# Tidying of the one-off first-tile work: ortho squares on the scalar queue, residual and nibble-build calls on the vector queue, and a wrapped load line

A Trainium2 kernel in raw Bass, reviewed for correctness before it was run.

## The reference

~~~python
import numpy as np
import jax
import jax.numpy as jnp
def _softmax(x, axis=-1):
    return jax.nn.softmax(x, axis=axis)
def _gelu(x):
    return jax.nn.gelu(x, approximate=True)
def _silu(x):
    return jax.nn.silu(x)
def _sigmoid(x):
    return jax.nn.sigmoid(x)
def _layernorm(x, axis=-1, eps=1e-05):
    m = jnp.mean(x, axis=axis, keepdims=True)
    v = jnp.var(x, axis=axis, keepdims=True)
    return (x - m) / jnp.sqrt(v + eps)
def _scatter_add(tgt, idx, src, axis=0):
    return tgt.at[idx].add(src)
def _segment_sum(src, seg, n):
    return jax.ops.segment_sum(src, seg, n)
kernel_name = 'mk_early_fusion_embed_d1_tok_img4096_r4_28623c'
def setup_inputs(seed: int=0):
    np.random.seed(seed)
    _w = jnp.asarray
    def _rec_inputs():
        import jax
        import jax.numpy as jnp
        _rk = jax.random.key(seed)
        x = -0.00348982 + 0.707501 * jax.random.normal(jax.random.fold_in(_rk, 1), (8, 128, 64, 2), jnp.float32)
        x_txt = jax.random.randint(jax.random.fold_in(_rk, 51), (8, 512), 0, 64, jnp.int32)
        return (x, x_txt)
    x, x_txt = _rec_inputs()
    def _L0_tok_setup():
        import jax, jax.numpy as jnp
        import numpy as np
        H, N, S, CH, LEN = (128, 64, 128, 1, 1024)
        def _s4d_kernel(log_dt, C, B, inv_A_real, A_imag, L):
            dt = jnp.exp(log_dt)
            Cc = C[..., 0] + 1j * C[..., 1]
            Bc = B[..., 0] + 1j * B[..., 1]
            A = -jnp.exp(inv_A_real) + 1j * A_imag
            rep = H // A.shape[0]
            A = jnp.tile(A, (rep, 1))
            Bc = jnp.tile(Bc, (rep, 1))
            dtA = A * dt[:, None]
            Cc = Bc[None, :, :] * Cc
            Cc = Cc * (jnp.exp(dtA) - 1.0) / A
            ell = jnp.arange(L, dtype=jnp.float32)
            V = jnp.exp(dtA[:, :, None] * ell)
            K = 2.0 * jnp.einsum('chn,hnl->chl', Cc, V).real
            return K.astype(jnp.float32)
        key = jax.random.key(seed)
        k1, k2 = jax.random.split(key, 2)
        log_dt = jax.random.uniform(k1, (H,), minval=float(np.log(0.001)), maxval=float(np.log(0.1))).astype(jnp.float32)
        inv_A_real = jnp.full((S, N), float(np.log(0.5)), dtype=jnp.float32)
        A_imag = jnp.tile((np.pi * jnp.arange(N, dtype=jnp.float32))[None, :], (S, 1))
        B = jnp.stack([jnp.ones((S, N), jnp.float32), jnp.zeros((S, N), jnp.float32)], axis=-1)
        C = (jax.random.normal(k2, (CH, H, N, 2)) * 0.5 ** 0.5).astype(jnp.float32)
        return {'log_dt': log_dt, 'C': C, 'B': B, 'inv_A_real': inv_A_real, 'A_imag': A_imag, 'L': LEN}
    _L0_tok_all = _L0_tok_setup()
    _L0_tok_in = {k: v for k, v in _L0_tok_all.items() if k in ('log_dt', 'B', 'inv_A_real', 'A_imag')}
    del _L0_tok_all
    def _L0_txt_setup():
        import jax, jax.numpy as jnp
        import numpy as np
        VOCAB = 64
        HDC_DIM = 1024
        DECAY = 0.95
        B, T = (8, 512)
        def _encode_trigrams(char_codebook, idx):
            chars = char_codebook[idx]
            chars_m1 = jnp.roll(chars, 1, axis=1).at[:, 0, :].set(0.0)
            chars_m2 = jnp.roll(chars, 2, axis=1).at[:, :2, :].set(0.0)
            trigrams = chars * jnp.roll(chars_m1, 1, axis=-1) * jnp.roll(chars_m2, 2, axis=-1)
            return 0.7 * trigrams + 0.3 * chars
        def _decay_matrix(T, dtype):
            i = jnp.arange(T)
            diffs = (i[:, None] - i[None, :]).astype(dtype)
            m = jnp.where(diffs >= 0, jnp.asarray(DECAY, dtype) ** diffs, 0.0)
            return m / jnp.sum(m, axis=-1, keepdims=True)
        key = jax.random.key(seed)
        k_cb, k_idx = jax.random.split(key)
        cb = jnp.sign(jax.random.normal(k_cb, (VOCAB, HDC_DIM), dtype=jnp.float32))
        cb = jnp.where(cb == 0, 1.0, cb)
        idx = jax.random.randint(k_idx, (B, T), 0, VOCAB)
        return {'char_codebook': cb, 'idx': idx}
    _L0_txt_all = _L0_txt_setup()
    _L0_txt_in = {k: v for k, v in _L0_txt_all.items() if k in ('char_codebook',)}
    del _L0_txt_all
    def _L0_attn_setup():
        import jax, jax.numpy as jnp
        import numpy as np
        BLOCK_H = 32
        BLOCK_W = 32
        N_FEAT = 1024
        K_FEAT = 1024
        key = jax.random.key(seed)
        k1, k2, k3 = jax.random.split(key, 3)
        data = jax.random.normal(k1, (4, 256, K_FEAT), dtype=jnp.float32)
        weight = jax.random.normal(k2, (N_FEAT, K_FEAT), dtype=jnp.float32) * 0.02
        nb, kb = (N_FEAT // BLOCK_H, K_FEAT // BLOCK_W)
        block_pattern = jax.random.randint(k3, (nb, kb), 0, 2, dtype=jnp.int32)
        mask = jnp.repeat(jnp.repeat(block_pattern, BLOCK_H, axis=0), BLOCK_W, axis=1)
        return {'data': data, 'weight': weight, 'mask': mask}
    _L0_attn_all = _L0_attn_setup()
    _L0_attn_in = {k: v for k, v in _L0_attn_all.items() if k in ('weight', 'mask')}
    del _L0_attn_all
    def _L0_ffn_setup():
        import jax, jax.numpy as jnp
        import numpy as np
        B, S = (4, 512)
        IN, OUT = (1024, 1024)
        SPARSITY = 0.05
        ALPHA = 1.0
        def _dequant(base_packed, scales):
            low = base_packed & 15
            high = base_packed >> 4 & 15
            offs = jnp.stack([low, high], axis=-1).reshape(base_packed.shape[0], -1)
            return (offs.astype(jnp.float32) - 8.0) * scales
        key = jax.random.key(seed)
        k1, k2, k3, k4, k5 = jax.random.split(key, 5)
        x = jax.random.normal(k1, (B, S, IN), dtype=jnp.float32)
        base_packed = jax.random.randint(k2, (OUT, IN // 2), 0, 64, dtype=jnp.int32)
        scales = jax.random.uniform(k3, (OUT, 1), dtype=jnp.float32, minval=0.001, maxval=0.02)
        mask = jax.random.bernoulli(k4, SPARSITY, (OUT, IN))
        w_ortho = jax.random.normal(k5, (OUT, IN), dtype=jnp.float32) * 0.01 * mask
        return {'x': x, 'base_packed': base_packed, 'scales': scales, 'w_ortho': w_ortho}
    _L0_ffn_all = _L0_ffn_setup()
    _L0_ffn_in = {k: v for k, v in _L0_ffn_all.items() if k in ('base_packed', 'scales', 'w_ortho')}
    del _L0_ffn_all
    return {'x': x, 'x_txt': x_txt, 'L0_tok_log_dt': _L0_tok_in['log_dt'], 'L0_tok_B': _L0_tok_in['B'], 'L0_tok_inv_A_real': _L0_tok_in['inv_A_real'], 'L0_tok_A_imag': _L0_tok_in['A_imag'], 'L0_txt_char_codebook': _L0_txt_in['char_codebook'], 'L0_attn_weight': _L0_attn_in['weight'], 'L0_attn_mask': _L0_attn_in['mask'], 'L0_ffn_base_packed': _L0_ffn_in['base_packed'], 'L0_ffn_scales': _L0_ffn_in['scales'], 'L0_ffn_w_ortho': _L0_ffn_in['w_ortho']}
def reference(x, x_txt, L0_tok_log_dt, L0_tok_B, L0_tok_inv_A_real, L0_tok_A_imag, L0_txt_char_codebook, L0_attn_weight, L0_attn_mask, L0_ffn_base_packed, L0_ffn_scales, L0_ffn_w_ortho):
    import jax
    import jax.numpy as jnp
    def _L0_tok_ref(log_dt, C, B, inv_A_real, A_imag, L):
        import jax, jax.numpy as jnp
        import numpy as np
        H, N, S, CH, LEN = (128, 64, 128, 1, 1024)
        def _s4d_kernel(log_dt, C, B, inv_A_real, A_imag, L):
            dt = jnp.exp(log_dt)
            Cc = C[..., 0] + 1j * C[..., 1]
            Bc = B[..., 0] + 1j * B[..., 1]
            A = -jnp.exp(inv_A_real) + 1j * A_imag
            rep = H // A.shape[0]
            A = jnp.tile(A, (rep, 1))
            Bc = jnp.tile(Bc, (rep, 1))
            dtA = A * dt[:, None]
            Cc = Bc[None, :, :] * Cc
            Cc = Cc * (jnp.exp(dtA) - 1.0) / A
            ell = jnp.arange(L, dtype=jnp.float32)
            V = jnp.exp(dtA[:, :, None] * ell)
            K = 2.0 * jnp.einsum('chn,hnl->chl', Cc, V).real
            return K.astype(jnp.float32)
        return _s4d_kernel(log_dt, C, B, inv_A_real, A_imag, L)
    def _L0_txt_ref(char_codebook, idx):
        import jax, jax.numpy as jnp
        import numpy as np
        VOCAB = 64
        HDC_DIM = 1024
        DECAY = 0.95
        B, T = (8, 512)
        def _encode_trigrams(char_codebook, idx):
            chars = char_codebook[idx]
            chars_m1 = jnp.roll(chars, 1, axis=1).at[:, 0, :].set(0.0)
            chars_m2 = jnp.roll(chars, 2, axis=1).at[:, :2, :].set(0.0)
            trigrams = chars * jnp.roll(chars_m1, 1, axis=-1) * jnp.roll(chars_m2, 2, axis=-1)
            return 0.7 * trigrams + 0.3 * chars
        def _decay_matrix(T, dtype):
            i = jnp.arange(T)
            diffs = (i[:, None] - i[None, :]).astype(dtype)
            m = jnp.where(diffs >= 0, jnp.asarray(DECAY, dtype) ** diffs, 0.0)
            return m / jnp.sum(m, axis=-1, keepdims=True)
        hdc = _encode_trigrams(char_codebook, idx)
        M = _decay_matrix(hdc.shape[1], hdc.dtype)
        return jnp.einsum('ts,bsd->btd', M, hdc)
    def _L0_attn_ref(data, weight, mask):
        import jax, jax.numpy as jnp
        import numpy as np
        BLOCK_H = 32
        BLOCK_W = 32
        N_FEAT = 1024
        K_FEAT = 1024
        N, K = weight.shape
        nb, kb = (N // BLOCK_H, K // BLOCK_W)
        block_mask = mask.reshape(nb, BLOCK_H, kb, BLOCK_W).astype(jnp.float32).sum(axis=(1, 3)) > 0
        elem_mask = jnp.repeat(jnp.repeat(block_mask, BLOCK_H, axis=0), BLOCK_W, axis=1)
        w_masked = weight * elem_mask.astype(weight.dtype)
        out = jnp.einsum('bsk,nk->bsn', data, w_masked)
        return out
    def _L0_ffn_ref(x, base_packed, scales, w_ortho):
        import jax, jax.numpy as jnp
        import numpy as np
        B, S = (4, 512)
        IN, OUT = (1024, 1024)
        SPARSITY = 0.05
        ALPHA = 1.0
        def _dequant(base_packed, scales):
            low = base_packed & 15
            high = base_packed >> 4 & 15
            offs = jnp.stack([low, high], axis=-1).reshape(base_packed.shape[0], -1)
            return (offs.astype(jnp.float32) - 8.0) * scales
        w = _dequant(base_packed, scales) + ALPHA * w_ortho
        return jnp.einsum('bsi,oi->bso', x, w)
    h = _L0_tok_ref(L0_tok_log_dt, x, L0_tok_B, L0_tok_inv_A_real, L0_tok_A_imag, 1024)
    h = jnp.concatenate([h, _L0_txt_ref(L0_txt_char_codebook, x_txt)], axis=1)
    h = h + _L0_attn_ref(_layernorm(h, axis=-1), L0_attn_weight, L0_attn_mask)
    h = h + _L0_ffn_ref(_layernorm(h, axis=-1), L0_ffn_base_packed, L0_ffn_scales, L0_ffn_w_ortho)
    return h
_drawn_inputs = setup_inputs
def setup_inputs(seed=0):
    import zlib
    import numpy as np
    out = dict(_drawn_inputs(seed))
    spreads = {'L0_tok_inv_A_real': (-0.6931471824645996, 0.2)}
    factors = {}
    for name, (base, spread) in spreads.items():
        noise = np.random.default_rng([zlib.crc32(name.encode()), seed]).standard_normal(out[name].shape)
        drawn = base * np.exp(spread * noise) if base else spread * noise
        out[name] = jnp.asarray(drawn.astype(out[name].dtype))
    for name, factor in factors.items():
        out[name] = (out[name] * factor).astype(out[name].dtype)
    return out
~~~

## The kernel before

This version passed the check below.

Parts that the change does not touch are left out, as marked.

~~~python
from contextlib import ExitStack
import concourse.bass as bass
from concourse import mybir
ALU = mybir.AluOpType
ACT = mybir.ActivationFunctionType
AX = mybir.AxisListType
F32 = mybir.dt.float32
F16 = mybir.dt.float16
I32 = mybir.dt.int32
P = 128
EPS = 1e-5
DECAY = 0.95
TOP = float(2 ** 15)
ZS = 1024.0
EXPONENT = 0x7F800000
MAGIC = 12582912.0
LOG2E = 1.4426950408889634
LN2_HI, LN2_LO = 0.693359375, -2.12194440e-4
INV_2PI = 0.15915494309189535
PI2_A = 6.28125
PI2_B = round((6.283185307179586 - PI2_A) * 2 ** 21) / 2 ** 21
PI2_C = 6.283185307179586 - PI2_A - PI2_B
PI_DOWN = 3.1415925
RSQRT = 1597463007.0 + 14 * 2.0 ** 23
EXP_POLY = [1 / 5040, 1 / 720, 1 / 120, 1 / 24, 1 / 6, 0.5, 1.0, 1.0]
def fusion_kernel(nc, x, x_txt, log_dt, B, inv_A_real, A_imag, codebook, weight, mask,
                  packed, scales, ortho, out):
    CH, H, N, _ = x.shape
    NB, T = x_txt.shape
    V, D = codebook.shape
    KT = D // P
    HD = D // 2
    TILES = T // P
    CW = 2 * P
    H2 = H // 2
    HG = 8
    GROUPS = H2 // HG
    LOGS = 10
    CONSTS = 12
    LA = 7
    assert D == 1024 and V == 64 and 2 * V == P and N == 64 and H == P
    assert TILES == 4 and CH % 4 == 0 and GROUPS == NB == 8
    with ExitStack() as ctx:
        def sb(name, shape, dt):
            return ctx.enter_context(nc.sbuf_tensor(name, shape, dt))
        def ps(name, shape, dt):
            return ctx.enter_context(nc.psum_tensor(name, shape, dt))
        def sem(name):
            return ctx.enter_context(nc.semaphore(name))
# ... lines 50 to 93 left out
        U = sb("U", [P, HG, 2, P], F32)
        Ut = sb("Ut", [P, HG, 2, P // 2], F32)
        Y = sb("Y", [P, HG, 2, KT, CH], F32)
        Yb = sb("Yb", [P, HG, 2, 2, KT * CH], F32)
        C = sb("C", [P, CH, 2, H2], F32)
# ... lines 99 to 111 left out
        sig = z
        w2hi_i = w2[0][:, :, :].rearrange("p a b -> p (a b)").bitcast(I32)
        w2lo_i = w2[1][:, :, :].rearrange("p a b -> p (a b)").bitcast(I32)
        MB = 3
# ... lines 116 to 124 left out
        NT = LOGS * H2
        uf = U[:, :, :, :].rearrange("p a b c -> p (a b c)")
        yf = Yb[:, :, :, :, :].rearrange("p a b c d -> p (a b c d)")
        tmp = [uf[:, n * NT:(n + 1) * NT] for n in range(3)] + [yf[:, n * NT:(n + 1) * NT] for n in range(3)]
        ld_cb, ld_pk, ld_sc, ld_tok, ld_x = (sem(n) for n in ("ld_cb", "ld_pk", "ld_sc", "ld_tok", "ld_x"))
        ld_w = [sem(f"ld_w{r}") for r in range(KT)]
        ld_mk = [sem(f"ld_mk{n}") for n in range(MB)]
# ... lines 132 to 163 left out
        LNS, LN_VAR, LN_OUT = 8, 3, 8
# ... lines 165 to 168 left out
        def after(eng, s, count):
            if not isinstance(count, int) or count > 0:
                eng.wait_ge(s, count)
        NBT = NB + CH // TILES
        def text_batch(g):
            return not isinstance(g, int) or g < NB
        def makes(g, j):
            if not isinstance(g, int):
                return "text"
            q = 2 * g + j // 2 + 1
            return "text" if q < 2 * NB else "token" if q < 2 * NBT else None
        def group_of(g, j):
            if isinstance(g, int) and g >= NB - 1:
                return NB - 1 if (g, j) == (NB - 1, 1) else None
            return g if j == 3 else None
# ... lines 184 to 187 left out
                for j in range(TILES):
                    tile(g, j)
            for g in range(NB - 1, NBT):
                for j in range(TILES):
                    tile(g, j)
        def columns(par, d):
            return s32[par][:, d if par == 0 else d % 4, :]
        def turn_bank(l, m):
            return (psT if m % 4 < 2 else (psB, psA)[l])[:, m % 2, :]
        block = ctx.enter_context(nc.Block())
        @block.sync
        def _(sp):
            def load_idx(g, par):
                if isinstance(g, int):
                    row = x_txt[g:g + 1, 0:CW] if par == 0 else x_txt[g:g + 1, CW - 2:T]
                else:
                    row = x_txt[bass.ds(g, 1), 0:CW] if par == 0 else x_txt[bass.ds(g, 1), CW - 2:T]
                sp.dma_start(idx[par][:, :], row.broadcast_to([P, row.shape[1]])).then_inc(ld_idx[par], 16)
            def turn_h(par, half):
                part = slice(4 * half, 4 * half + 4)
                for rows, cols in zip(h_rows, (s_hi[par], s_lo[par])):
                    sp.dma_start_transpose(out=rows[:, part, :, :].rearrange("p a b c -> p (a b) c"),
                                           in_=cols[:, part, :].rearrange("p a b -> p (a b)"))\
                        .then_inc(h_turned[half], 16)
            def turn_z(i, z_cols):
                sp.wait_ge(zlo_ready, i + 1)
                sp.sem_inc(turn_allowed, 1)
                if z_cols is not z_last:
                    after(sp, l2_done, 2 * i)
                    sp.sem_inc(turn_allowed, 1)
                for cols, rows in zip(z_cols, z_rows):
                    sp.dma_start_transpose(out=cols[:, :, :], in_=rows).then_inc(z_turned, 16)
            def load_w1(r):
                after(sp, mask_summed, r - MB + 1)
                sp.dma_start(mk[r % MB], mask[r * P:(r + 1) * P, :]).then_inc(ld_mk[r % MB], 16)
                sp.dma_start(w1_nat[:, r, :], weight[r * P:(r + 1) * P, :]).then_inc(ld_w[r], 16)
            for half in range(2):
                sp.dma_start(cb_nat[half * V:(half + 1) * V, :], codebook).then_inc(ld_cb, 16)
            load_idx(0, 0)
            load_idx(0, 1)
            load_w1(0)
            for n, v in enumerate((inv_A_real, A_imag)):
                sp.dma_start(ai_nat[:, n * P:(n + 1) * P].rearrange("h (a n) -> h a n", a=2),
                             v.rearrange("(a h) n -> h a n", a=2)).then_inc(ld_tok, 16)
            sp.dma_start(b_nat[:, 0:2 * P].rearrange("h (a n) -> h a n", a=2),
                         B.rearrange("(a h) n r -> h a (n r)", a=2)).then_inc(ld_tok, 16)
            for hh in range(2):
                sp.dma_start(ein[hh * N:(hh + 1) * N, 0, :],
                             log_dt[hh * H2:(hh + 1) * H2].rearrange("(a h) -> a h", a=1).broadcast_to([N, H2]))\
                    .then_inc(ld_tok, 16)
                sp.dma_start(x_nat.rearrange("p (c q) -> p c q", c=CH)[:, :, hh * P:(hh + 1) * P],
                             x[:, hh * H2:(hh + 1) * H2, :, :].rearrange("c h n r -> h c (n r)"))\
                    .then_inc(ld_x, 16)
            sp.dma_start(sc[:, :], scales.rearrange("(r p) a -> p (r a)", p=P),
                         allow_slow_non_contiguous=True).then_inc(ld_sc, 16)
            for r in range(1, KT):
                load_w1(r)
            sp.dma_start(w2hi_i.rearrange("p (r k) -> p r k", r=KT), packed.rearrange("(r p) k -> p r k", p=P)).then_inc(ld_pk, 16)
            def load_ortho(r):
                sp.dma_start(w2_nat(r), ortho[r * P:(r + 1) * P, :]).then_inc(ld_or[r], 16)
            for r in range(2):
                load_ortho(r)
            for half in range(2):
                sp.wait_ge(lo_ready, 4 * half + 4)
                turn_h(0, half)
            for r in range(2, KT):
                if r in (2, 6):
                    sp.wait_ge(w_turned[0], KT if r == 2 else 2 * KT)
                load_ortho(r)
            def text_out(g, j):
                rows = slice(H + j * P, H + (j + 1) * P)
                return out[g, rows, :] if isinstance(g, int) else \
                    out[bass.ds(g, 1), rows, :].rearrange("a p d -> (a p) d")
            def store(g, j):
                i = TILES * g + j
                sp.wait_ge(out_ready, 2 * i + 2)
                dst = out[TILES * (g - NB) + j, 0:H, :] if isinstance(g, int) and g >= NB else text_out(g, j)
                sp.dma_start(dst, hrow[j][:, :]).then_inc(stored[j], 16)
            def tile(g, j):
                i, q = TILES * g + j, 2 * g + j // 2
                if not (isinstance(g, int) and g == 0 and j == 0):
                    turn_z(i - 1, (z_hi, z_lo))
                if j % 2 == 0 and (not isinstance(g, int) or g < NB - 1):
                    sp.wait_ge(hot_ready, 2 * g + j // 2 + 1)
                    load_idx(g + 1, j // 2)
                if j >= 2:
                    store(g, j - 2)
                elif not isinstance(g, int) or g > 0:
                    store(g - 1, j + 2)
                if j % 2 == 1 and makes(g, j) is not None:
                    sp.wait_ge(hrow_ready, i + 1)
                    for half in range(2):
                        sp.wait_ge(lo_ready, KT * (q + 1) + 4 * half + 4)
                        sp.sem_inc(turn_allowed, 1)
                        turn_h((j // 2 + 1) % 2, half)
            whole(sp, tile)
            turn_z(TILES * NBT - 1, z_last)
            store(NBT - 1, 2)
            for h in range(2):
                half = slice(h * HD, (h + 1) * HD)
                sp.wait_ge(out_ready, 2 * (TILES * NBT - 1) + h + 1)
                sp.dma_start(out[CH - 1, 0:H, half], hrow[3][:, half]).then_inc(stored[3], 16)
            for j in range(TILES):
                sp.wait_ge(stored[j], 16 * (NBT + j // 3))
        @block.tensor
        def _(pe):
            def spread_sum(n, cols, bank):
                pe.wait_ge(cols_ready, n)
                pe.matmul(bank[:, 0, 0:KT], ones[:, :], cols, start=True, stop=True).then_inc(sum_spread, 1)
            def gather(q, d, par):
                n = KT * q + d
                if d == 0:
                    pe.wait_ge(hot_ready, q + 1)
                after(pe, prod_ready, n)
                pe.matmul(psG[:, 0, 0:CW], cb[:, 1 + d * P:1 + (d + 1) * P], hot[par][:, 1:CW + 1],
# ... lines 303 to 317 left out
            def layer1(q, i, j, h):
                after(pe, h1_ready, 2 * (i - 1) + h + 1)
                for k in range(KT):
                    if j % 2 == 0 and h == 0:
                        pe.wait_ge(hi_ready, KT * q + k + 1)
                        pe.wait_ge(lo_ready, KT * q + k + 1)
# ... lines 324 to 415 left out
                    if m in (7, 11):
                        slot(2 + m // 11)
                return step
            def tile(g, j):
                i, q, kind = TILES * g + j, 2 * g + j // 2, makes(g, j)
                def slot(s):
                    if kind == "text":
                        gather(q + 1, 4 * (j % 2) + s, (j // 2 + 1) % 2)
                first, w2_turns = (isinstance(g, int) and (g, j) == (0, n) for n in range(2))
                second = not (first or w2_turns)
                slot(0)
                if first:
                    layer1(0, 1, 1, 0)
                elif second:
                    layer1(q, i, j, 0)
                if w2_turns:
                    spread_sum(1, sq8[:, :], psT)
                slot(1)
                if first:
                    layer1(0, 1, 1, 1)
                elif second:
                    layer1(q, i, j, 1)
                if isinstance(g, int) and (g, j) == (NB - 1, 2):
                    spread_sum(2, kmax[:, :], psT)
                if w2_turns:
                    pe.wait_ge(w_scaled[1], 1)
                    pe.wait_ge(z_turned, 32)
                    turn_weights(1, w2_nat, before_w2(slot), lambda h, k: product2(h, k, (z_hi, z_lo)))
                else:
                    slot(2)
                if second:
                    layer2(i - 1, 0, (z_hi, z_lo))
                group = group_of(g, j)
                if not w2_turns:
                    slot(3)
                if second:
                    layer2(i - 1, 1, (z_hi, z_lo))
                if group is not None:
                    token_group(group)
            whole(pe, tile)
            last = TILES * NBT - 1
            layer2(last, 0, z_last)
            layer2(last, 1, z_last)
        @block.scalar
        def _(act):
            def gathered(n):
                act.wait_ge(c12_done, n + 1)
                after(act, prod_ready, n)
                act.activation(c1s[:, :], psG[:, 0, 0:CW], ACT.Identity, scale=cs[:, 8:9]).then_inc(c1_ready, 1)
            def high(n, par, d, made, m):
                act.wait_ge(made, m + 1)
                act.activation(s_hi[par][:, d, :], columns(par, d), ACT.Copy).then_inc(hi_ready, 1)
            def ortho_square(r):
                act.wait_ge(ld_or[r], 16)
                after(act, w2_squared, r)
                act.activation(junk, w2_nat(r), ACT.Square, accum_out=squares[:, 1, r:r + 1])\
                    .then_inc(w2_squared, 1)
            PREPARE = {0: (6, 7)}
            def weights_high_part(l, w, m):
                half, k = m // KT, m % KT
                act.wait_ge(w_turned[l], m + 1)
                if l == 1 and 4 <= k and half == 0:
                    act.wait_ge(w2_built, k + 1)
                act.activation(w[0][:, k, half * HD:(half + 1) * HD], turn_bank(l, m), ACT.Identity,
                               scale=ws[l][:, 1:2]).then_inc(w_hi[l], 1)
            def rows_high(g, q, j, i, col):
                for half in range(2):
                    act.wait_ge(h_turned[half], 32 * (q + 1))
                after(act, stored[j], 16 * g)
                act.activation(hrow[j].rearrange("p (a b) -> p a b", a=KT), h_rows[0][:, :, j % 2, :], ACT.Identity,
                               scale=rowscale[:, col:col + 1]).then_inc(hhi_ready, 1)
            def std(l, i):
                act.wait_ge(ln_step[l], LNS * i + LN_VAR)
                act.activation(ln[l][:, 5:6], mv[l][:, 1:2], ACT.Sqrt, bias=eps[:, :])\
                    .then_inc(std_ready[l], 1)
            act.wait_ge(cb_scaled, 1)
            act.activation(cb[:, 2:D + 2], cb_nat[:, :], ACT.Identity, scale=cs[:, 3:4]).then_inc(cb_hi, 1)
            act.activation(cb[:, 0:2], cb_nat[:, D - 2:D], ACT.Identity, scale=cs[:, 3:4]).then_inc(cb_hi, 1)
            act.wait_ge(trigram_scaled, 1)
            gathered(0)
            act.wait_ge(tok_turned, 1)
            act.activation(ein[:, 1, :], psT[:, 0, 0:H2], ACT.Copy)
            act.activation(prm[:, :, :].rearrange("p a b -> p (a b)"), psT[:, 0, H2:4 * H2], ACT.Copy)\
                .then_inc(tok_taken, 1)
            for half in range(2):
                act.wait_ge(tok_turned, 2 + half)
                act.activation(C[:, half * 4:(half + 1) * 4, :, :].rearrange("p a b c -> p (a b c)"),
                               (psT if half == 0 else psB)[:, 1, :], ACT.Copy).then_inc(tok_taken, 1)
            for r in range(KT):
                high(r, 0, r, scanned, r)
                if r < KT - 1:
                    gathered(r + 1)
                act.wait_ge(masked, r + 1)
                act.activation(junk, w1_nat[:, r, :], ACT.Square, accum_out=squares[:, 0, r:r + 1])\
                    .then_inc(w1_squared, 1)
                act.wait_ge(mean_ready, r + 1)
                act.wait_ge(w1_squared, r + 1)
                act.activation(w1_nat[:, r, :], w1_nat[:, r, :], ACT.Identity, bias=nmean[:, r:r + 1])\
                    .then_inc(centred, 1)
            act.wait_ge(w_scaled[0], 1)
            for m in range(2 * KT):
                if m == 5:
                    rows_high(0, 0, 0, 0, 0)
                elif m == 8:
                    ortho_square(0)
                elif m == 11:
                    std(0, 0)
                elif m == 13:
                    ortho_square(1)
                weights_high_part(0, w1, m)
            for r in range(2, 6):
                ortho_square(r)
            def tile(g, j):
                i, q, kind = TILES * g + j, 2 * g + j // 2, makes(g, j)
                text, par = text_batch(g), (j // 2 + 1) % 2
                col = j if text else TILES
                def slot_in(s):
                    d = 4 * (j % 2) + s
                    if kind == "text":
                        gathered(KT * (q + 1) + d)
                    elif kind == "token":
                        c = 2 * (q + 1 - 2 * NB)
                        act.wait_ge(tok_scaled, 1)
                        act.wait_ge(l1_done, 2 * i)
                        act.wait_ge(lo_ready, KT * (q + 1) + d - 3)
                        act.activation(columns(par, d), tok[:, d, c:c + 2, :].rearrange("p a b -> p (a b)"),
                                       ACT.Identity, scale=ks[:, 1:2]).then_inc(tok_copied, 1)
                def slot_out(s):
                    d = 4 * (j % 2) + s
                    if kind == "text":
                        high(KT * (q + 1) + d, par, d, scanned, KT * (q + 1) + d)
                    elif kind == "token":
                        high(KT * (q + 1) + d, par, d, tok_copied, KT * (q + 1 - 2 * NB) + d)
                def normalised():
                    act.wait_ge(ln_step[1], LNS * i + LN_OUT)
                    after(act, zlo_ready, i)
                    act.activation(z[:, :], hrow[j][:, :], ACT.Identity, bias=ln[1][:, 4:5],
                                   scale=ln[1][:, 3:4]).then_inc(z_ready, 1)
                    after(act, z_turned, 32 * i)
                    act.wait_ge(z_ready, i + 1)
                    act.activation(z_rows[0], z[:, :], ACT.Copy, scale=ZS).then_inc(zhi_ready, 1)
                def prepare(s):
                    if isinstance(g, int) and g == 0 and j == 0:
                        for r in PREPARE.get(s, ()):
                            ortho_square(r)
                if kind != "token":
                    slot_in(0)
                tile00, tile01 = (isinstance(g, int) and (g, j) == (0, n) for n in range(2))
                if not tile00:
                    rows_high(g, q, j, i, col)
                if kind != "token":
                    slot_out(0)
                std(1 if tile00 else 0, i)
                prepare(0)
                if tile01:
                    act.wait_ge(base_ready, 1)
                    act.activation(tmp[3], tmp[0], ACT.Sin)
                    act.activation(tmp[4], tmp[0], ACT.Sin, scale=0.5).then_inc(sines, 1)
                if kind == "token":
                    slot_in(0)
                    slot_out(0)
                slot_in(1)
                if not tile01:
                    slot_out(1)
                if tile01:
                    act.wait_ge(w_scaled[1], 1)
                    for m in range(2 * KT):
                        weights_high_part(1, w2, m)
                        if m == 4:
                            slot_out(1)
                        elif m in (7, 11):
                            slot_in(2 + m // 11)
                        elif m in (8, 12):
                            slot_out(2 + m // 12)
                if tile00:
                    normalised()
                if not tile01:
                    slot_in(2)
                if not tile00:
                    std(1, i)
                if not tile01:
                    slot_out(2)
                if not tile00:
                    normalised()
                if not tile01:
                    slot_in(3)
                    slot_out(3)
                group = group_of(g, j)
                if group is not None:
                    for b in range(2):
                        act.wait_ge(kmm_done, 2 * group + b + 1)
                        first = HG * group + 4 * b
                        act.activation(
                            tok_heads[:, :, :, bass.ds(first, 4)].rearrange("p m a u -> p u a m"),
                            psT[:, b, :].rearrange("p (u a m) -> p u a m", u=4, a=2), ACT.Copy)\
                            .then_inc(tok_ready, 1)
            whole(act, tile)
        @block.vector
        def _(dve):
            steps = [0]
            def link(ins):
                steps[0] += 1
                ins.then_inc(dstep, 1)
                dve.wait_ge(dstep, steps[0])
            def power_of_two(out, in_, ready):
                dve.tensor_scalar(out.bitcast(I32), in_.bitcast(I32), EXPONENT, None, ALU.bitwise_and)\
                    .then_inc(ready, 1)
            def weight_scale(l):
                w = ws[l]
                dve.wait_ge(sum_spread, l + 1)
                link(dve.tensor_reduce(w[:, 0:1], (psA, psT)[l][:, 0, 0:KT], AX.X, ALU.add))
# ... lines 627 to 645 left out
            def one_hot(q, par):
                cols = CW if par == 0 else CW + 2
                loaded = 16 * (q // 2 + 1) if isinstance(q, int) else 16 * batch_of[0]
                dve.wait_ge(ld_idx[par], loaded)
                after(dve, c0_done, KT * (q - 1))
# ... lines 651 to 653 left out
            def encode(q, d, par, i, between=lambda s: None):
# ... lines 655 to 663 left out
                dve.wait_ge(enc_ready, n + 1)
                if i is not None and d % 4 == 0:
                    after(dve, l1_done, 2 * i)
                if par == 1:
# ... lines 668 to 744 left out
            link(dve.tensor_scalar(rowcoef[:, 0:TILES], rowscale[:, 0:TILES], ws[0][:, 2:3], None, ALU.mult))
            def build(r):
                dve.wait_ge(w2_squared, r + 1)
                pair = w2_nat(r).rearrange("p (m b) -> p m b", b=2)
                for b, nib in enumerate((w2lo_i, w2hi_i)):
                    ins = dve.scalar_tensor_tensor(out=pair[:, :, b], in0=nib[:, r * HD:(r + 1) * HD],
                                                   scalar=sc28[:, r:r + 1], in1=pair[:, :, b],
# ... lines 752 to 800 left out
                    dve.wait_ge(ln_step[0], LNS * i + LN_OUT)
                dve.wait_ge(l1_done, 2 * i + h + 1)
                part = hrow[j][:, h * HD:(h + 1) * HD]
                dve.scalar_tensor_tensor(out=part, in0=psA[:, h, :], scalar=ln[0][:, 4:5], in1=part,
                                         op0=ALU.mult, op1=ALU.add).then_inc(h1_ready, 1)
            def between(m):
                if m == 3:
                    one_hot(1, 1)
                    dve.wait_ge(ld_sc, 16)
                    dve.tensor_scalar(sc28[:, :], sc[:, :], 2.0 ** -28, None, ALU.mult).then_inc(nibbles, 1)
                elif m == 5:
                    dve.wait_ge(ld_pk, 16)
                    dve.tensor_scalar(w2hi_i, w2hi_i, 0x88, None, ALU.bitwise_xor).then_inc(nibbles, 1)
                elif m == 7:
                    rows_low(0, 0, 0)
                elif m == 9:
                    statistics(0, 0, 0)
                elif m == 13:
                    normalise(0, 0, rowcoef[:, 0:1])
                    residual(0, 0, 0)
            def between_w2(slot_in, slot_out):
                def step(m):
                    if m == 0:
                        slot_in(1)
                    elif 1 <= m <= 4:
                        build(3 + m)
                    elif m == 5:
                        slot_out(1)
                    elif m in (8, 12):
                        slot_in(2 + m // 12)
                    elif m in (9, 13):
                        slot_out(2 + m // 13)
                    elif m == 15:
                        statistics(1, 1, 1)
                return step
            weights_low(0, w1, between)
            residual(0, 0, 1)
            statistics(1, 0, 0)
            def low_nibbles():
                dve.wait_ge(nibbles, 2)
                dve.tensor_scalar(w2lo_i, w2hi_i, 28, None, ALU.logical_shift_left).then_inc(nibbles, 1)
            def high_nibbles():
                dve.wait_ge(nibbles, 3)
                dve.tensor_scalar(w2hi_i, w2hi_i, 4, 28, ALU.logical_shift_right, ALU.logical_shift_left)\
                    .then_inc(nibbles, 1)
                dve.wait_ge(nibbles, 4)
            def tile(g, j):
                i, q, kind = TILES * g + j, 2 * g + j // 2, makes(g, j)
                text, par = text_batch(g), (j // 2 + 1) % 2
                first = isinstance(g, int) and g == 0
                batch_of[0] = g + 2
                def slot_in(s):
                    if kind == "text":
                        encode(q + 1, 4 * (j % 2) + s, par, i)
                def slot_out(s):
                    if kind is not None:
                        low(KT * (q + 1) + 4 * (j % 2) + s, par, 4 * (j % 2) + s)
                def build_one(r):
                    if isinstance(g, int) and (g, j) == (0, 0):
                        build(r)
                if not first or j >= 2:
                    finish(i - 2, (j + 2) % 4, 1)
                slot_in(0)
                if first and j == 1:
                    weight_scale(1)
                col = j if text else TILES
                if not first or j > 0:
                    rows_low(j, i, col)
                    statistics(0, i, j)
                if first and j == 0:
                    low_nibbles()
                if kind != "token":
                    slot_out(0)
                if first and j == 0:
                    high_nibbles()
                    build(0)
                if not first or j > 0:
                    normalise(0, i, rowcoef[:, col:col + 1])
                if not first or j > 0:
                    residual(i, j, 0)
                if first and j == 1:
                    residual(i, j, 1)
                    dve.wait_ge(base_ready, 1)
                    dve.reciprocal(norm[:, :], norm[:, :]).then_inc(norm_ready, 1)
                if isinstance(g, int) and (g, j) == (NB - 1, 2):
                    dve.wait_ge(sum_spread, 3)
                    link(dve.tensor_reduce(ks[:, 0:1], psT[:, 0, 0:GROUPS], AX.X, ALU.add))
                    link(dve.tensor_scalar(ks[:, 2:3], ks[:, 0:1], 1e-30, None, ALU.max))
                    link(dve.reciprocal(ks[:, 3:4], ks[:, 2:3]))
                    link(dve.tensor_scalar(ks[:, 3:4], ks[:, 3:4], TOP, None, ALU.mult))
                    power_of_two(ks[:, 1:2], ks[:, 3:4], tok_bits)
                    dve.wait_ge(tok_bits, 1)
                    link(dve.reciprocal(rowscale[:, TILES:TILES + 1], ks[:, 1:2]))
                    dve.tensor_tensor(rowcoef[:, TILES:TILES + 1], rowscale[:, TILES:TILES + 1], ws[0][:, 2:3],
                                      ALU.mult).then_inc(tok_scaled, 1)
                if kind == "token":
                    slot_out(0)
                tile01 = first and j == 1
                if not tile01:
                    slot_in(1)
                    slot_out(1)
                if not first or j > 1:
                    residual(i, j, 1)
                    statistics(1, i, j)
                elif j == 0:
                    normalise(1, i, None)
                    build(1)
                    build(2)
                if tile01:
                    weights_low(1, w2, between_w2(slot_in, slot_out))
                else:
                    slot_in(2)
                if not first or j > 0:
                    normalise(1, i, None)
                if not tile01:
                    slot_out(2)
                if j % 2 == 1 and (not isinstance(g, int) or q + 2 < 2 * NB):
                    one_hot(q + 2, j // 2)
                if not first or j >= 1:
                    finish(i - 1, (j + 3) % 4, 0)
                z_low(i)
                if not tile01:
                    slot_in(3)
                    build_one(3)
                    slot_out(3)
                if first and j == 0:
                    dve.wait_ge(w2_squared, KT)
                    link(dve.tensor_scalar(sq8[:, :], sc[:, :], 8.0, None, ALU.mult))
                    link(dve.tensor_tensor(sq8[:, :], sq8[:, :], sq8[:, :], ALU.mult))
                    dve.tensor_tensor(sq8[:, :], sq8[:, :], squares[:, 1, :], ALU.add).then_inc(cols_ready, 1)
                group = group_of(g, j)
                if group is not None:
                    dve.wait_ge(tok_ready, 2 * group + 2)
                    dve.tensor_reduce(kmax[:, bass.ds(group, 1)], tok_heads[:, :, :, bass.ds(HG * group, HG)],
                                      AX.XYZ, ALU.max, apply_absolute_value=True).then_inc(kmax_ready, 1)
                if isinstance(g, int) and (g, j) == (NB - 1, 1):
                    dve.wait_ge(kmax_ready, GROUPS)
                    dve.sem_inc(cols_ready, 1)
            whole(dve, tile)
            last = TILES * NBT - 1
            finish(last - 1, 2, 1)
            finish(last, 3, 0)
            finish(last, 3, 1)
        @block.gpsimd
        def _(pool):
            made = [0]
            def const(ins):
                made[0] += 1
                ins.then_inc(consts, 1)
                pool.wait_ge(consts, made[0])
            const(pool.memset(ident[:, :], 0.0))
            const(pool.affine_select(out=ident[:, :], in_=ident[:, :], compare_op=ALU.not_equal, fill=1.0, base=0,
                                     pattern=[[-1, P]], channel_multiplier=1))
            const(pool.memset(decay[:, :], DECAY))
            const(pool.memset(sig[:, 0:HD], 1.0))
            const(pool.memset(ones[:, :], 1.0))
            const(pool.memset(eps[:, :], EPS))
            for half in range(2):
                const(pool.iota(pid[half * V:(half + 1) * V, :], pattern=[[0, 1]], base=0, channel_multiplier=1))
            const(pool.tensor_copy(pidf[:, :], pid[:, :]))
            const(pool.memset(blocks[:, :], 1.0))
            const(pool.affine_select(out=blocks[:, :].rearrange("p (a b) -> p a b", b=32),
                                     in_=blocks[:, :].rearrange("p (a b) -> p a b", b=32), compare_op=ALU.is_ge,
                                     fill=0.0, base=0, pattern=[[-32, 4], [0, 32]], channel_multiplier=1))
            const(pool.affine_select(out=blocks[:, :].rearrange("p (a b) -> p a b", b=32),
                                     in_=blocks[:, :].rearrange("p (a b) -> p a b", b=32), compare_op=ALU.is_ge,
                                     fill=0.0, base=31, pattern=[[32, 4], [0, 32]], channel_multiplier=-1))
            assert made[0] == CONSTS
            count = [0]
            def link(ins):
                count[0] = count[0] + 1
                ins.then_inc(pool_step, 1)
                pool.wait_ge(pool_step, count[0])
            def ts(out, in_, s1, op0, s2=None, op1=ALU.bypass):
                link(pool.tensor_scalar(out, in_, s1, s2, op0, op1) if s2 is not None
                     else pool.tensor_scalar(out, in_, s1, None, op0))
            def tt(out, a, b, op):
                link(pool.tensor_tensor(out, a, b, op))
            def exp(dst, src, k, r, p):
                ts(src, src, 87.0, ALU.min, -87.0, ALU.max)
                ts(k, src, LOG2E, ALU.mult, MAGIC, ALU.add)
# ... lines 982 to 1057 left out
            GSTEPS = 4 + 4 * LA + 4 * (LOGS - LA) + 1
# ... lines 1059 to 1096 left out
_INS = ["x", "x_txt", "L0_tok_log_dt", "L0_tok_B", "L0_tok_inv_A_real", "L0_tok_A_imag", "L0_txt_char_codebook",
        "L0_attn_weight", "L0_attn_mask", "L0_ffn_base_packed", "L0_ffn_scales", "L0_ffn_w_ortho"]
def kernel(**inputs):
# ... lines 1100 to 1105 left out
    for name in _INS:
        a = _np.ascontiguousarray(inputs[name])
        arrays[f"in_{name}"] = a
        args.append(nc.dram_tensor(f"in_{name}", a.shape, _mybir.dt.from_np(a.dtype), kind="ExternalInput").ap())
    heads, times, features = inputs["x"].shape[1], inputs["x_txt"].shape[1], inputs["L0_attn_weight"].shape[0]
    shape = (inputs["x"].shape[0], heads + times, features)
    args.append(nc.dram_tensor("out", shape, _mybir.dt.float32, kind="ExternalOutput").ap())
# ... lines 1113 to 1116 left out
~~~

## The change

The edit simplifies how work peculiar to the first tile is written. The `PREPARE` table and its `prepare` helper become a direct loop over the last two ortho row blocks under `tile00`. The `build_one` wrapper becomes a plain conditional `build(3)`, and two adjacent blocks with the same guard are merged. A long DMA line is wrapped. Each engine should emit the same instruction stream as before.

~~~diff
--- before.py
+++ after.py
@@ -241,9 +241,10 @@
             sp.dma_start(sc[:, :], scales.rearrange("(r p) a -> p (r a)", p=P),
                          allow_slow_non_contiguous=True).then_inc(ld_sc, 16)
             for r in range(1, KT):
                 load_w1(r)
-            sp.dma_start(w2hi_i.rearrange("p (r k) -> p r k", r=KT), packed.rearrange("(r p) k -> p r k", p=P)).then_inc(ld_pk, 16)
+            sp.dma_start(w2hi_i.rearrange("p (r k) -> p r k", r=KT), packed.rearrange("(r p) k -> p r k", p=P))\
+                .then_inc(ld_pk, 16)
             def load_ortho(r):
                 sp.dma_start(w2_nat(r), ortho[r * P:(r + 1) * P, :]).then_inc(ld_or[r], 16)
             for r in range(2):
                 load_ortho(r)
@@ -469,9 +470,8 @@
                 act.wait_ge(ld_or[r], 16)
                 after(act, w2_squared, r)
                 act.activation(junk, w2_nat(r), ACT.Square, accum_out=squares[:, 1, r:r + 1])\
                     .then_inc(w2_squared, 1)
-            PREPARE = {0: (6, 7)}
             def weights_high_part(l, w, m):
                 half, k = m // KT, m % KT
                 act.wait_ge(w_turned[l], m + 1)
                 if l == 1 and 4 <= k and half == 0:
@@ -553,21 +553,19 @@
                                    scale=ln[1][:, 3:4]).then_inc(z_ready, 1)
                     after(act, z_turned, 32 * i)
                     act.wait_ge(z_ready, i + 1)
                     act.activation(z_rows[0], z[:, :], ACT.Copy, scale=ZS).then_inc(zhi_ready, 1)
-                def prepare(s):
-                    if isinstance(g, int) and g == 0 and j == 0:
-                        for r in PREPARE.get(s, ()):
-                            ortho_square(r)
                 if kind != "token":
                     slot_in(0)
                 tile00, tile01 = (isinstance(g, int) and (g, j) == (0, n) for n in range(2))
                 if not tile00:
                     rows_high(g, q, j, i, col)
                 if kind != "token":
                     slot_out(0)
                 std(1 if tile00 else 0, i)
-                prepare(0)
+                if tile00:
+                    for r in range(6, KT):
+                        ortho_square(r)
                 if tile01:
                     act.wait_ge(base_ready, 1)
                     act.activation(tmp[3], tmp[0], ACT.Sin)
                     act.activation(tmp[4], tmp[0], ACT.Sin, scale=0.5).then_inc(sines, 1)
@@ -854,11 +852,8 @@
                         encode(q + 1, 4 * (j % 2) + s, par, i)
                 def slot_out(s):
                     if kind is not None:
                         low(KT * (q + 1) + 4 * (j % 2) + s, par, 4 * (j % 2) + s)
-                def build_one(r):
-                    if isinstance(g, int) and (g, j) == (0, 0):
-                        build(r)
                 if not first or j >= 2:
                     finish(i - 2, (j + 2) % 4, 1)
                 slot_in(0)
                 if first and j == 1:
@@ -875,9 +870,8 @@
                     high_nibbles()
                     build(0)
                 if not first or j > 0:
                     normalise(0, i, rowcoef[:, col:col + 1])
-                if not first or j > 0:
                     residual(i, j, 0)
                 if first and j == 1:
                     residual(i, j, 1)
                     dve.wait_ge(base_ready, 1)
@@ -920,9 +914,10 @@
                     finish(i - 1, (j + 3) % 4, 0)
                 z_low(i)
                 if not tile01:
                     slot_in(3)
-                    build_one(3)
+                    if first and j == 0:
+                        build(3)
                     slot_out(3)
                 if first and j == 0:
                     dve.wait_ge(w2_squared, KT)
                     link(dve.tensor_scalar(sq8[:, :], sc[:, :], 8.0, None, ALU.mult))
~~~

## The check

The check is the build for the chip, then a run in the instruction-level simulator with its race detector on. The run must end, and the outputs must be finite and agree with the reference within bounds. The ways it can end:

A. it passes
B. a data race: two accesses to the same memory (SBUF, PSUM or DRAM) that nothing orders, a PSUM bank conflict among them
C. a semaphore race: a wait that different increments can meet, or an increment or clear that is not ordered with a wait and can change what the wait sees
D. deadlock or hang: instructions wait on each other for ever, whether the build finds the cycle, the simulator stops, or the run times out
E. NaN or inf turns up in an output or on the way
F. wrong values: finite, but they differ from the reference by more than the check allows
G. a read of memory that was never written or still holds another tile's data, or an access out of bounds
H. the build refuses the kernel: no space, an operand or instruction that the hardware rules do not allow, or a check of the builder such as low-precision accumulation
I. the chip stops the program with an error

## The review, before the run

The parent version passed, so the question is whether any engine's instruction order, operands or semaphore counts move. Each hunk is traced in order of risk.

**Scalar queue, ortho squares.**
- Before, `PREPARE = {0: (6, 7)}` and `prepare(0)` ran `ortho_square(6)` and `ortho_square(7)` when `g` was the integer 0 and `j == 0`.
- Now `if tile00: for r in range(6, KT)` runs them. `KT = D // P = 1024 // 128 = 8`, so `r` is again 6 and 7.
- `tile00` is assigned above the use, with the same integer test. A dynamic `g` gives False, as before.
- The position after `std(1 if tile00 else 0, i)` and before the `tile01` sines is unchanged.
- `prepare` was called only with 0, and the scalar block is shown in full, so no dangling `PREPARE` or `prepare` remains.
- The new loop makes `r` a local of the scalar `tile`. Neither `tile` nor its inner helpers read an outer `r`, so there is no unbound name.

**Count of `w2_squared`.**
- The weight loop gives blocks 0 and 1, `range(2, 6)` gives 2 to 5, and tile (0,0) gives 6 and 7. That is 8 increments.
- `after(act, w2_squared, r)` asks for `r` before block `r`, so writes to the shared `junk` stay ordered.
- The vector queue waits `w2_squared >= r + 1` in `build(r)`, then `dve.wait_ge(w2_squared, KT)` before adding `squares[:, 1, :]`. The count 8 is met exactly.
- `ortho_square(6)` needs `ld_or[6]`. Sync issues that load after `w_turned[0] >= 2 * KT`, before its first tile, as it did before. No new wait cycle appears.

**Vector queue, `build`.**
- `build_one(3)` called `build(3)` only for integer `g`, `(g, j) == (0, 0)`. `first` is `isinstance(g, int) and g == 0`, so `first and j == 0` is the same predicate.
- The call stays under `if not tile01`, between `slot_in(3)` and `slot_out(3)`.
- Builds run 0, then 1 and 2, then 3 in tile (0,0), and `build(3 + m)` for `m` 1 to 4 gives 4 to 7 in tile (0,1). All eight blocks are built once, in order.
- The vector `tile` body is shown whole and has no other call of `build_one`.

**Vector queue, `residual`.**
- Two consecutive blocks guarded by `not first or j > 0` become one. Nothing stood between them, so `normalise(0, ...)` is still followed by `residual(i, j, 0)`.
- Half 1 comes under `first and j == 1`, or later under `not first or j > 1`. Tile (0,0) gets both halves before the loop. That is two `h1_ready` increments per tile, which matches `layer1`'s wait for `2 * (i - 1) + h + 1`.
- The PSUM read in `residual` follows `dve.wait_ge(l1_done, 2 * i + h + 1)`, and the next writer follows `h1_ready`. The Trainium skill's PSUM page makes overlapping access by two engines to one bank and quadrant an error, but this ordering is untouched.

**Sync queue.** The packed load is only split with a backslash. The destination, source and `.then_inc(ld_pk, 16)` are identical, and `dve.wait_ge(ld_pk, 16)` still matches.

**Everything else.** Buffers, shapes, dtypes, constants, loop bounds and numerics do not change. No operand becomes newly illegal, no new uninitialised read appears, and `stored`, `z_turned`, `turn_allowed` and `hot_ready` keep their sequences.

The place that deserves the least trust is the inlined ortho loop, since it swaps a table lookup for a bound and a flag and adds a local name. The values, guard and scope all work out the same. What remains is some dependence in the parts not shown, and the removed names could not be reached there: each is local to a block or to a `tile` body that is visible.

Chances: A 97%, B 0.5%, C 0.5%, D 0.5%, E 0.2%, F 0.5%, G 0.2%, H 0.5%, I 0.1%.

Forecast: A.

## The result

The version passed the check.

## Which parts matter

Each of these was run through the same check:

- the change without its part at lines 245 to 245 (from `sp.dma_start(w2hi_i.rearrange("p (r k) -> p r k", r=KT), packed.rearra`) of the kernel before: passed the check
- the change without its part at lines 473 to 473 (from `PREPARE = {0: (6, 7)}`) of the kernel before: passed the check

## Why

The change alters how three pieces of first-tile work are written. By reading, every queue still issues the same instructions in the same order, and the version passed.

**Ortho squares on the scalar queue.** The table `PREPARE = {0: (6, 7)}` becomes `for r in range(6, KT)`. `KT = D // P = 1024 // 128 = 8`, so `r` is still 6 and 7. The old guard, integer `g` equal to 0 and `j == 0`, is the first flag of `tile00, tile01`, which is assigned above the use. The loop keeps its place after `std(1 if tile00 else 0, i)` and before the sines under `tile01`.

The count holds. The weight loop squares blocks 0 and 1, `range(2, 6)` squares four more, and tile (0, 0) squares two. That makes 8 increments of `w2_squared`. `after(act, w2_squared, r)` orders the writes to the shared `junk`. On the vector queue `dve.wait_ge(w2_squared, r + 1)` keeps `build(r)` from overwriting a block before its square is taken, and `dve.wait_ge(w2_squared, KT)` is met exactly.

A lower bound of 7 would have skipped block 6. `ortho_square(7)` would then wait for a count of 7 that stands at 6, and only its own queue could raise it, so the scalar queue would stop there (not run). Without the `tile00` guard, tile (0, 1) would read blocks 6 and 7, which `build` rewrites in that tile, and each later tile would overwrite two columns of `squares` (not run).

**`build(3)` on the vector queue.** `build_one` tested `(g, j) == (0, 0)` with integer `g`. `first and j == 0` is the same test, and the call stays between `slot_in(3)` and `slot_out(3)`. The blocks are built once each: 0, then 1 and 2, then 3 in tile (0, 0), and 4 to 7 from `build(3 + m)` in tile (0, 1). With `first` alone as the guard, tiles (0, 2) and (0, 3) would also have called it. `build` writes in place on `pair`, so the block would have been changed again (not run).

**`residual` on the vector queue.** Two adjacent blocks had the guard `not first or j > 0`, with nothing between them. Merging them keeps `normalise(0, ...)` ahead of `residual(i, j, 0)`. Tile (0, 0) gets its two halves before the loop, at `m == 13` and after `weights_low(0, w1, between)`. Each later tile gets two calls, so `h1_ready` rises by two per tile, as the wait `2 * (i - 1) + h + 1` in `layer1` expects. A `residual(i, j, 0)` one indent too far left would have run a second time in tile (0, 0). It would have added into `hrow` twice and left `h1_ready` one ahead (not run).

**The packed load.** Only the line break moved. `.then_inc(ld_pk, 16)` and its wait `dve.wait_ge(ld_pk, 16)` are unchanged.

**What the runs show.** The full change passed. It also passed with the load left on one line, and with the `PREPARE` line kept, which is then an unused name. Neither partial run isolates the scalar loop, `build(3)` or the `residual` merge. Those rest on the full pass and on reading. No run compares the instruction streams of the two versions.

## On a chip

No chip run is shown for either version, so a pass in the simulator leaves the real timing between the queues open. The code as read gives the chip the same instructions, waits and increments as before, so whatever was open for the earlier version stays open and nothing new is added.

## The review in hindsight

The forecast was right. The deciding step was to turn each rewritten guard into values: `range(6, KT)` with `KT` worked out as 8, `first and j == 0` set beside the old `(g, j) == (0, 0)`, and the eight `w2_squared` increments counted against the wait for `KT`. It also checked that the removed names had no remaining use, and that the new local `r` hid no name that an inner helper reads.

It named the inlined ortho loop as the place least to be trusted. That was a fair choice, since a table lookup became a bound and a flag there; neither partial run tested that loop by itself. No real flaw stands out.

## What to carry to other kernels

In a tidying change to a kernel with hand-written semaphores, work out each rewritten guard and loop bound as values, and check that the call keeps its position among its neighbours on the queue. Then recount every semaphore the moved calls raise against each of its waits. Search for uses of each removed name, and see whether a new loop variable hides one that an inner function reads. A line wrapped within one statement, or a table that nothing reads any more, should change nothing the machine sees; the two partial runs here, which both passed, agree with that.
